# Two attention layers per image: global with relative positions, windowed with registers

A Trainium2 kernel in raw Bass, and a series of changes to it. Each change is traced through the code, then its result is given.

The kernel takes 16 images through a global attention layer with relative positions (layer 0) and a windowed attention layer with register tokens (layer 1). Every engine walks the same list of stages from `before_loop`, a `Fori` loop over `block_stages`, and `after_loop`, so one image's layer 1 overlaps another image's layer 0. `plan` attaches side jobs to the steps of a main stage: `rel` for position terms, `stat` for normalisation sums, and `max` for softmax maxima. The tensor engine writes each job into one of three PSUM banks, and the scalar or vector engine reads it. The last `max` job of each part, the row job, transposes the maxima, the vector engine writes them to `mrow`, and the sync engine copies that row into `AR` or `A1`; semaphores counted per image order all of this.

## The inputs

The reference program's inputs, by name, type and shape:

~~~text
x: float32 [16, 32, 32, 192]
L0_conv_w_qkv: float32 [576, 192]
L0_conv_b_qkv: float32 [576]
L0_conv_w_proj: float32 [192, 192]
L0_conv_b_proj: float32 [192]
L0_conv_rel_pos_h: float32 [63, 16]
L0_conv_rel_pos_w: float32 [63, 16]
L1_conv_registers: float32 [16, 192]
L1_conv_qkv_w: float32 [576, 192]
L1_conv_qkv_b: float32 [576]
L1_conv_out_w: float32 [192, 192]
L1_conv_out_b: float32 [192]
~~~

## The kernel

This version passes the check below. Parts that the changes do not touch are left out, as marked.

~~~python
import concourse.bass as bass
from concourse import mybir
from contextlib import ExitStack
B, H, W, C = 16, 32, 32, 192
S = H * W
NH, D = 12, 16
G, GH = 3, 4
TT = S // 128
CH = C // 2
REG = 16
KW = S + 32
WIN = 7
EPS = 1e-5
BIG = 60000.0
ROWS_MAX = (96, 112)
ROWS = 113
GC = GH * D
CG = C // 32
RELS = 4
QD, VAR, SLOTS = S // 4, 4, 3
PHASES = (2 * G, G)
UNITS = (2 * G * TT, G * (TT + 1))
STEPS = (UNITS[0] * 2, G * (2 + TT * GH))
ITEMS = (GH * 4 * 2, GH * TT)
HALF_UNITS = (6, 9)
SCORES, JOBS = (4, 3), 3
JOB_BANKS = ((4, 5, 7), (3, 4, 5))
TAIL = 3
RING = 2
def is_image(image, n):
    return isinstance(image, int) and image == n
def start_row(q):
    return min(max(q - WIN // 2, 0), H - WIN)
def key_rows(qt):
    return start_row(4 * qt), start_row(4 * qt + 3) + WIN
def query_rows(kt):
    seen = [q for q in range(H) if start_row(q) <= 4 * kt + 3 and start_row(q) + WIN > 4 * kt]
    return seen[0], seen[-1] + 1
def max_jobs(layer, image, part):
    return [("max", layer, image, part, n) for n in range(ITEMS[layer] + 1)]
def rel_jobs(image, g):
    return [("rel", 0, image, g, n) for n in range(RELS)]
def stat_jobs(layer, image):
    return [("stat", layer, image, 0, n) for n in range(2)]
MOVES = ("fill", "ask")
def fill(image, phase):
    return "fill", 0, image, phase, 0
def ask(image, phase):
    return "ask", 0, image, phase, 0
def cost(job):
    return {"rel": 4, "stat": 1, "max": (7, 5)[job[1]]}[job[0]]
def evenly(jobs, first, end):
    total, at, placed = sum(cost(job) for job in jobs), 0, []
    for job in jobs:
        placed.append((first + at * (end - first) // total, job))
        at += cost(job)
    return placed
def plan(steps, placed):
    after, jobs = [[] for _ in range(steps)], []
    for place, job in sorted(placed, key=lambda p: p[0]):
        if job[0] in MOVES:
            after[place].append((0, job, None))
            continue
        before = jobs[len(jobs) - JOBS] if len(jobs) >= JOBS else None
        after[place].append((len(jobs), job, before))
        jobs.append(job)
    return after
def in_turn(*jobs):
    return plan(len(jobs), list(enumerate(jobs)))
def last_job(after):
    jobs = [job for entries in after for _, job, _ in entries if job[0] not in MOVES]
    return jobs[-1] if jobs else None
def plan_l0(image, i1, n0):
    if is_image(image, 0):
        placed = evenly(max_jobs(0, image, 1), 0, 13) + evenly(max_jobs(0, image, 2), 13, 28)
    else:
        placed = evenly(max_jobs(0, image, 2), 0, 20)
    placed += evenly(max_jobs(0, image, 3), 27, 45) + evenly(max_jobs(0, image, 4), 45, 61)
    placed += evenly(max_jobs(0, image, 5), 61, 77)
    placed += [(8 + n, job) for n, job in enumerate(rel_jobs(image, 2))]
    placed += [(16 * p - 33, ask(image, p)) for p in (3, 4, 5)] + [(16 * p - 32, fill(image, p)) for p in (3, 4, 5)]
    if i1 is not None:
        placed += evenly(max_jobs(1, i1, 0), 13, 32) + evenly(max_jobs(1, i1, 1), 77, 94)
    if n0 is not None:
        placed += [(40 + 10 * n, job) for n, job in enumerate(stat_jobs(0, n0))]
    return plan(STEPS[0], placed)
def plan_l1(image, i0, n0):
    last = [(65 + 5 * n, job) for n, job in enumerate(stat_jobs(1, i0) if i0 is not None else [])]
    if n0 is None:
        placed = evenly(max_jobs(1, image, 2), 34 if i0 is None else 5, 62)
        return plan(STEPS[1], placed + last + (evenly(max_jobs(1, image, 1), 0, 28) if i0 is None else []))
    placed = evenly(max_jobs(1, image, 2), 0, 25)
    placed += [(2 + n, job) for n, job in enumerate(rel_jobs(n0, 0))]
    placed += [(0, ask(n0, 0)), (5, fill(n0, 0)), (6, ask(n0, 1)), (6, fill(n0, 1))]
    placed += [(24 + n, job) for n, job in enumerate(rel_jobs(n0, 1))]
    placed += [(28, ask(n0, 2)), (28, fill(n0, 2))]
    placed += evenly(max_jobs(0, n0, 0) + max_jobs(0, n0, 1), 25, STEPS[1] - TAIL)
    return plan(STEPS[1], placed + last)
def first_phases(image, *more):
    first = max_jobs(0, image, 0)
    return in_turn(*[ask(image, p) for p in range(SLOTS)], *rel_jobs(image, 0), fill(image, 0), fill(image, 1),
                   *first[:20], *rel_jobs(image, 1), fill(image, 2), *first[20:], *more)
def block_stages(i0, i1, n0):
    if i1 is not None:
        yield "prep", 1, i1, []
    if i0 is not None:
        if n0 is not None:
            yield "stats", 0, n0, []
        yield "main", 0, i0, plan_l0(i0, i1, n0)
        yield "out", 0, i0, []
    else:
        yield "jobs", 1, i1, in_turn(*max_jobs(1, i1, 0))
    if n0 is not None:
        yield "prep", 0, n0, []
    if i0 is not None:
        yield "stats", 1, i0, []
    if i1 is not None:
        yield "main", 1, i1, plan_l1(i1, i0, n0)
        yield "out", 1, i1, []
    else:
        yield "jobs", 0, n0, first_phases(n0, *max_jobs(0, n0, 1), *stat_jobs(1, i0))
def before_loop():
    yield "stats", 0, 0, []
    yield "jobs", 0, 0, in_turn(*stat_jobs(0, 0))
    yield "prep", 0, 0, []
    yield "jobs", 0, 0, first_phases(0)
    yield from block_stages(0, None, 1)
def after_loop():
    yield from block_stages(B - 1, B - 2, None)
    yield from block_stages(None, B - 1, None)
def attention_kernel(nc, x, wqkv0, bqkv0, wo0, bo0, relh, relw, regs, wqkv1, bqkv1, wo1, bo1, out):
    F32, F16 = mybir.dt.float32, mybir.dt.float16
    ALU, ACT, AX = mybir.AluOpType, mybir.ActivationFunctionType, mybir.AxisListType
    WQKV, BQKV, WO, BO = (wqkv0, wqkv1), (bqkv0, bqkv1), (wo0, wo1), (bo0, bo1)
# ... lines 135 to 137 left out
    with ctx:
        def sb(name, shape, dt=F32):
            return ctx.enter_context(nc.sbuf_tensor(name, shape, dt))
        def sem(name):
            return ctx.enter_context(nc.semaphore(name))
        def sems(name):
            return [sem(f"{name}_l0"), sem(f"{name}_l1")]
        AR = sb("AR", [128, SLOTS, VAR, 2, GH, QD], F16)
        K0 = sb("K0", [128, NH, S], F16)
        A1, K1 = sb("A1", [128, NH, S], F16), sb("K1", [128, NH, KW], F16)
        queries = nc.dram_tensor("queries", (G, 2, D, 4, GH, QD), F16).ap()
        biases = nc.dram_tensor("biases", (G, 2, 32, 2, 4, GH, QD), F16).ap()
        mid = nc.dram_tensor("mid", (B, 128, TT, C), F32).ap()
        V = [sb(f"V{n}", [128, TT, NH, D + 1]) for n in range(2)]
# ... lines 152 to 159 left out
        HI = flat[:, 0:G * S // 2].bitcast(F16).rearrange("p (g n) -> p g n", g=G)
        LO = flat[:, G * S // 2:G * S].bitcast(F16).rearrange("p (g n) -> p g n", g=G)
        WT = [sb(f"WT{n}", [CH + 1, 2, 3 * C]) for n in range(2)]
        WOT = [sb(f"WOT{n}", [CH + 1, 2, C]) for n in range(2)]
        ident = sb("ident", [128, 128])
        gmat = sb("gmat", [CH, CH])
        Z = sb("Z", [128, 2, 2, 48, 4], F16)
        QA = sb("QA", [128, 2, GH, QD], F16)
        relhi, rello = (xn[:, n, :].bitcast(F16).rearrange("p (k h q) -> p k h q", k=2, h=GH) for n in range(2))
        xsum = sb("xsum", [128, 2, C])
        xsq = sb("xsq", [128, C])
        onecol = sb("onecol", [128, 1])
        st = sb("st", [CH, 2, 2])
        gs = sb("gs", [CH, 2, 2])
        nrm = sb("nrm", [CH, 4, 2])
        epsc = sb("epsc", [CH, 2])
        negh = sb("negh", [CH, 2])
        scratch = sb("scratch", [CH, 5])
        negone = sb("negone", [CH, 2])
        mx = sb("mx", [128, ITEMS[0] // 2, 2])
        mxc = [sb("mxc0", [128, ITEMS[0] // 2]), sb("mxc1", [128, ITEMS[1]])]
        mrow = [sb("mrow0", [ITEMS[0] // 2, SLOTS, 128], F16), sb("mrow1", [ITEMS[1], G, 128], F16)]
        rcp = sb("rcp", [128, 2, 4, NH])
        wnat = flat[0:GC, 0:9 * C].rearrange("p (m c) -> p m c", m=9)
        wonat = flat[0:GC, 9 * C:12 * C].rearrange("p (m c) -> p m c", m=3)
        rtab = flat[0:63, 12 * C:12 * C + 256].rearrange("p (k c) -> p k c", k=2)
        rnat = flat[:, 12 * C + 256:13 * C + 256]
        flip = flat[0:63, 14 * C + 64:14 * C + 127]
        oneh = probs[0:32, 0, :, :].bitcast(F16).rearrange("p m n -> p (m n)").rearrange("p (m n) -> p m n", m=4)
        mask = probs[0:32, 1, :, :].bitcast(F16).rearrange("p m n -> p (m n)").rearrange("p (m n) -> p m n", m=4)
        ones = xres[0:1, :, :].bitcast(F16).rearrange("p t c -> p (t c)")[:, 0:KW]
        rhi = xres[0:GC, 4, 0:48].bitcast(F16).rearrange("p (g n) -> p g n", g=G)
# ... lines 192 to 194 left out
        P = ctx.enter_context(nc.psum_tensor("P", [128, 8, 512], F32))
        def banks(a, n, rows=128):
            return P[0:rows, a:a + n, :].rearrange("p b n -> p (b n)")
        xin_in, xres_in = sem("xin_in"), sem("xres_in")
        pool_steps = sems("pool_steps")
        stat_done = sems("stat_done")
        stat_used = sems("stat_used")
        nb_done = sems("nb_done")
        xT_done = sems("xT_done")
        xn_act, xn_dve = sems("xn_act"), sems("xn_dve")
        qk_done = sems("qk_done")
        hi_done, lo_done = sems("hi_done"), sems("lo_done")
        v_done = sems("v_done")
        vc_done = sems("vc_done")
        q_in = [sem(f"q_in_set{k}") for k in range(2)]
        k_in = [[sem(f"k_in_l{m}_set{k}") for k in range(2)] for m in range(2)]
        rel_done, relhi_done, rello_done = sem("rel_done"), sem("relhi_done"), sem("rello_done")
        queries_out = [sem(f"queries_out{g}") for g in range(G)]
        biases_out = [sem(f"biases_out{g}") for g in range(G)]
        qa_in = [sem(f"qa_in{g}") for g in range(G)]
        ar_in = [sem(f"ar_in{p}") for p in range(PHASES[0])]
        ones_done, ones_again = sems("ones_done"), sem("ones_again")
        mid_out, mid_in = sem("mid_out"), sem("mid_in")
        smax_done = sems("smax_done")
        smax_used = sems("smax_used")
        comb_done = sem("comb_done")
        mrow_in = [[sem(f"mrow_in{p}_l{n}") for p in range(PHASES[n])] for n in range(2)]
        st_done = sems("st_done")
        p_done = sems("p_done")
        pv_done = sems("pv_done")
        o_done = sems("o_done")
        ot_done = sems("ot_done")
        rcp_done = sems("rcp_done")
        on_done = sems("on_done")
        ob_done = sems("ob_done")
        obc_done = sems("obc_done")
        y_done = sems("y_done")
        res_done = sems("res_done")
        out_in = sem("out_in")
        PER_ITEMS = [PHASES[n] * (ITEMS[n] + 1) for n in range(2)]
        PER_Q, PER_K, PER_QA, PER_AR = 12 * 16, 12 * 16, 4 * 16, 6 * 16
        PER_QUERIES, PER_BIASES = 8 * 16, 4 * 16
        PER_MROW = (VAR * 16, 16)
        SUM_STEPS, POOL_STEPS = 3 * TT - 2, 3 * TT - 2 + 5
        ROWS_IN, KEYS_IN = (4 + NH - 1 + 12) * 16, 4 * 16
        w_in = sems("w_in")
        tab_in = sem("tab_in")
        scratch_zero = sem("scratch_zero")
        consts_done = sem("consts_done")
        rows_done = sem("rows_done")
        rows_in, keys_in = sem("rows_in"), sem("keys_in")
        onehot_done = sem("onehot_done")
# ... lines 247 to 258 left out
        def qk_cols(t, k):
            return t[:, 0:2 * C].rearrange("p (g k c) -> p g k c", g=G, k=2)[:, :, k, :]
        def run_stages(eng, stage):
            for s in before_loop():
                stage(*s)
            with eng.Fori(1, B - 1) as i:
                for s in block_stages(i, i - 1, i + 1):
                    stage(*s)
            for s in after_loop():
                stage(*s)
        def consumed(job):
            kind, layer, image, part, n = job
            if kind == "rel":
                return rello_done, (image * G + part) * RELS + n + 1
            if kind == "stat":
                return stat_used[layer], image * 2 + n + 1
            return smax_used[layer], image * PER_ITEMS[layer] + part * (ITEMS[layer] + 1) + n + 1
        def rel_view(bank, n, operand):
            table, part = n // 2, 8 * (n % 2)
            t = operand[:, table, :, :].rearrange("p h (l w) -> p h l w", w=16)
            if table == 0:
                return bank.rearrange("p (l h w) -> p h l w", l=8, h=GH), t[:, :, part:part + 8, :]
            return bank.rearrange("p (w h l) -> p h l w", w=8, h=GH), t[:, :, :, part:part + 8]
        def rows_to_operands(queue, L, im, part, copies, done, take_wait=None):
            def wait(ready, groups):
                queue.wait_ge(ready[L], im * G + groups)
                if take_wait:
                    take_wait((hi_done, lo_done).index(ready) + (0 if groups == 1 else 2))
            for k, (lo, hi) in enumerate(((0, 1), (1, G))):
                for n, (dst, r, src) in enumerate(copies):
                    if n == 0:
                        wait(hi_done, hi)
                    elif src is LO and copies[n - 1][2] is HI:
                        wait(lo_done, hi)
                    for j in range(GH):
                        row = part * GC + D * j
                        queue.dma_start(dst[r:r + D, GH * lo + j:GH * hi:GH, 0:S],
                                        src[row:row + D, lo:hi, :]).then_inc(done[k], 16)
        def blocked(t):
            return t.rearrange("p (v l w) -> p l v w", v=2, w=16)
        def as_image(t):
            return t.rearrange("p (l v w) -> p l v w", v=2, w=16)
        @block.sync
        def _(sp):
            sp.dma_start(xin[:], x_t[0]).then_inc(xin_in, 16)
            for n in range(2):
# ... lines 305 to 314 left out
                if n == 0:
                    for k, t in enumerate((relh, relw)):
                        for copy in range(8):
                            sp.dma_start(rtab[:, k, copy * D:(copy + 1) * D], t).then_inc(tab_in, 16)
# ... lines 319 to 321 left out
            def static_keys():
                sp.wait_ge(onehot_done, 1)
                for r, n in ((0, 0), (1, 0), (32, 1), (33, 1)):
                    sp.dma_start(K0[r:r + 2 * D - 1:2, :, :],
                                 oneh[0:D, n:n + 1, :].broadcast_to((D, NH, S))).then_inc(keys_in, 16)
            def static_rows():
                sp.wait_ge(rows_done, 1)
                for r, n in ((48, 0), (80, 1)):
                    sp.dma_start(K1[r:r + 32, :, 0:S],
                                 oneh[:, 2 + n:3 + n, :].broadcast_to((32, NH, S))).then_inc(rows_in, 16)
                    sp.dma_start(A1[r:r + 32, :, :],
                                 mask[:, n:n + 1, :].broadcast_to((32, NH, S))).then_inc(rows_in, 16)
                for h in range(NH):
                    sp.dma_start(K1[112:113, h, :], ones).then_inc(rows_in if h < NH - 1 else out_in, 16)
                sp.wait_ge(regkv_done, 1)
                for r, src in ((0, rhi), (16, rlo), (32, rhi)):
                    for j in range(GH):
                        sp.dma_start(K1[r:r + D, j:NH:GH, S:KW], src[D * j:D * j + D, :, :]).then_inc(rows_in, 16)
            def query_blocks(im, g):
                sp.wait_ge(queries_out[g], (im + 1) * PER_QUERIES)
                for a in range(4):
                    sp.dma_start(QA[32 * a:32 * a + 32, g % 2, :, :],
                                 queries[g, :, :, a, :, :].rearrange("s d h n -> (s d) h n")).then_inc(qa_in[g], 16)
            def biases_away(im, g):
                for s, (t, ready) in enumerate(((relhi, relhi_done), (rello, rello_done))):
                    sp.wait_ge(ready, (im * G + g + 1) * RELS)
                    for table in range(2):
                        sp.dma_start(biases[g, table, :, s].rearrange("k a h n -> k a (h n)"),
                                     t[:, table, :, :]).then_inc(biases_out[g], 16)
            def fill_slot(im, p):
                g, half = p // 2, p % 2
                if p >= SLOTS:
                    sp.wait_ge(st_done[0], im * STEPS[0] + (p - SLOTS + 1) * STEPS[0] // PHASES[0])
                else:
                    sp.wait_ge(biases_out[g], (im + 1) * PER_BIASES)
                for table in range(2):
                    for b in range(2):
                        rows_ = biases[g, table, D * b:D * b + D, :, 2 * half:2 * half + 2, :, :]
                        rows_ = rows_.rearrange("k s a h n -> (k s) (a h n)")
                        same = slice(2 * b, 2 * b + 2) if table == 0 else slice(b, VAR, 2)
                        sp.dma_start(AR[32 * table:32 * table + 32, p % SLOTS, same, :, :, :],
                                     rows_.unsqueeze(1).broadcast_to((32, 2, 2 * GH * QD))).then_inc(ar_in[p], 16)
            def operands_out(im):
                for g in range(G):
                    if g == 1:
                        query_blocks(im, 0)
                    if g == 1 and is_image(im, 0):
                        static_keys()
                    for s, (t, ready) in enumerate(((HI, hi_done), (LO, lo_done))):
                        sp.wait_ge(ready[0], im * G + g + 1)
                        for j in range(GH):
                            sp.dma_start(queries[g, s, :, :, j, :],
                                         t[D * j:D * j + D, g, :].rearrange("d (a n) -> d a n", a=4)
                                         ).then_inc(queries_out[g], 16)
            def moves(job):
                what, layer, image, part, n = job
                if what == "fill":
                    fill_slot(image, part)
                    if part in (0, 2):
                        query_blocks(image, part // 2 + 1)
                    if part == 1 and is_image(image, 0):
                        static_rows()
                if what == "rel" and n == RELS - 1:
                    biases_away(image, part)
                if what == "max" and n == ITEMS[layer]:
                    sp.wait_ge(*consumed(job))
                    if layer == 0:
                        for v in range(VAR):
                            sp.dma_start(AR[96:97, part % SLOTS, v, :, :, :],
                                         mrow[0][:, part % SLOTS, :]).then_inc(mrow_in[0][part], 16)
                    else:
                        sp.dma_start(A1[ROWS_MAX[1]:ROWS_MAX[1] + 1, GH * part:GH * part + GH, :],
                                     mrow[1][:, part, :]).then_inc(mrow_in[1][part], 16)
            def stage(kind, L, im, after):
                if kind == "prep":
                    if L == 0:
                        filled = im * PER_AR
                        for p in range(0 if is_image(im, 0) else PHASES[0]):
                            sp.wait_ge(ar_in[p], filled)
                        operands_out(im)
                    else:
                        rows_to_operands(sp, L, im, 0, ((A1, 0, HI), (A1, 16, HI), (A1, 32, LO)), q_in)
                if kind == "main" and L == 0 and not is_image(im, B - 1):
                    if not is_image(im, 0):
                        sp.wait_ge(out_in, im * 16)
                    sp.dma_start(xin[:], x_t[im + 1]).then_inc(xin_in, 16)
                for step, entries in enumerate(after):
                    if kind == "main" and L == 0 and step == STEPS[0] // G:
                        if is_image(im, 0):
                            sp.wait_ge(rows_in, ROWS_IN)
# ... lines 412 to 418 left out
                    for _, job, _ in entries:
                        moves(job)
                    if kind == "main" and L == 1 and step == STEPS[1] // 2:
                        seen = min(im + 3, B) if isinstance(im, int) else im + 3
                        moved, stored = seen * 4, im * 16 + 16
# ... lines 424 to 427 left out
                        sp.dma_start(xin[:], mid[im]).then_inc(mid_in, 16)
                if kind == "out" and L == 0:
                    sp.wait_ge(res_done[0], im * 4 + 4)
                    sp.dma_start(mid[im], xres[:]).then_inc(mid_out, 16)
                if kind == "out" and L == 1:
                    sp.wait_ge(res_done[1], im * 4 + 4)
                    sp.dma_start(out_t[im], xin[:]).then_inc(out_in, 16)
# ... lines 435 to 437 left out
        def _(pool):
            step = [0]
            def chained(ins):
                step[0] += 1
                ins.then_inc(pool_chain, 1)
                pool.wait_ge(pool_chain, step[0])
# ... lines 444 to 464 left out
            def static_rows():
                for n, v in ((0, 1.0), (1, 1.0), (2, BIG), (3, BIG)):
                    chained(nc.gpsimd.memset(oneh[:, n, :], v))
                    edge, parts = (16, VAR) if n < 2 else (W, 1)
                    for v in range(parts):
                        o = oneh[:, n, v * edge * edge:(v + 1) * edge * edge].rearrange("p (a b) -> p a b", b=edge)
                        pat = [[-1, edge], [0, edge]] if n % 2 == 0 else [[0, edge], [-1, edge]]
                        chained(nc.gpsimd.affine_select(out=o, in_=o, compare_op=ALU.is_equal, fill=0.0, base=0,
                                                        pattern=pat, channel_multiplier=1))
                    if n == 1:
                        chained(nc.gpsimd.memset(scratch[:, 4:5], 0.0))
                        nc.gpsimd.memset(scratch[:, 4:5], 0.0).then_inc(onehot_done, 1)
                        pool.wait_ge(onehot_done, 1)
                R = WIN // 2
                for n in range(2):
                    chained(nc.gpsimd.memset(mask[:, n, :], 0.0))
                    m = mask[:, n, :].rearrange("p (a b) -> p a b", b=W)
                    def select(lo, hi, base, step_q, cm):
                        sub = m[:, lo:hi, :] if n == 0 else m[:, :, lo:hi]
                        pat = [[step_q, hi - lo], [0, W]] if n == 0 else [[0, H], [step_q, hi - lo]]
                        chained(nc.gpsimd.affine_select(out=sub, in_=sub, compare_op=ALU.is_ge, fill=-BIG,
                                                        base=base, pattern=pat, channel_multiplier=cm))
                    select(0, R + 1, WIN - 1, 0, -1)
                    select(H - R - 1, H, WIN - H, 0, 1)
                    select(R + 1, H - R - 1, R - (R + 1), -1, 1)
                    select(R + 1, H - R - 1, R + (R + 1), 1, -1)
                nc.gpsimd.memset(ones, 1.0).then_inc(rows_done, 1)
                pool.wait_ge(rows_done, 1)
            def take_wait(n=4):
                nc.gpsimd.tensor_tensor(scratch[:, n:n + 1], negone[:, 0:1], negone[:, 1:2], ALU.mult)
            def statistics(L, im):
                tt, step = nc.gpsimd.tensor_tensor, [0]
                def counted(ins):
                    step[0] += 1
                    ins.then_inc(pool_steps[L], 1)
                def wait_steps():
                    pool.wait_ge(pool_steps[L], im * POOL_STEPS + step[0])
# ... lines 502 to 548 left out
            def copy(out_, in_, scale=1.0):
                return nc.scalar.activation(out_, in_, ACT.Copy, scale=scale)
# ... lines 551 to 565 left out
            def rows_moved():
                while prepared:
                    pl, pi = prepared.pop()
                    for g in range(G if pl == 0 else 0):
                        act.wait_ge(queries_out[g], (pi + 1) * PER_QUERIES)
                    for k in range(2):
                        if pl == 1:
                            act.wait_ge(q_in[k], (pi + 1) * PER_Q)
                        act.wait_ge(k_in[pl][k], (pi + 1) * PER_K)
# ... lines 575 to 633 left out
            def high_parts(entries, L):
                for at, job, _ in entries:
                    if job[0] == "ask":
                        ask_queries(job[2], job[3])
                    if job[0] == "rel":
                        act.wait_ge(rel_done, consumed(job)[1])
                        src, dst = rel_view(P[:, JOB_BANKS[L][at % JOBS], :], job[4], relhi)
                        copy(dst, src).then_inc(relhi_done, 1)
            def ask_queries(im, p):
                g, half = p // 2, p % 2
                act.wait_ge(queries_out[g], (im + 1) * PER_QUERIES)
                src = queries[g, :, :, 2 * half:2 * half + 2, :, :].rearrange("s d a h n -> (s d) (a h n)")
                for r, rows_ in ((64, 2 * D), (97, D)):
                    act.dma_start(AR[r:r + rows_, p % SLOTS, :, :, :, :],
                                  src[0:rows_, :].unsqueeze(1).broadcast_to((rows_, VAR, 2 * GH * QD))
                                  ).then_inc(ar_in[p], 16)
            def phase_out(im, p):
                half = p % 2
                rows_moved()
                act.wait_ge(pv_done[0], im * UNITS[0] + TT * (p + 1))
                copy(as_image(oraw[:, p // 2, half * 512:(half + 1) * 512]),
                     blocked(P[:, 6, :])).then_inc(o_done[0], 1)
            def local_out(im, g, half):
                rows_moved()
                act.wait_ge(pv_done[1], im * UNITS[1] + g * (TT + 1) + HALF_UNITS[half])
                copy(oraw[:, g, half * 512:(half + 1) * 512], P[:, 6 + half, :]).then_inc(o_done[1], 1)
            run_stages(act, stage)
        @block.vector
        def _(dve):
            V_ = nc.vector
            V_.memset(xn[CH:CH + 1, :, :], 1.0)
            V_.memset(P[:, 6:8, :], 0.0)
            V_.memset(K0[96:97, :, :], 1.0)
            V_.memset(K1[0:64, :, S:KW], 0.0)
            V_.memset(K1[64:112, :, S:KW], 0.0)
            for n in range(2):
                V_.memset(V[n][:, :, :, D:D + 1], 1.0)
            V_.memset(Z[:], 0.0)
            V_.memset(vreg[:], 0.0).then_inc(dve_set, 1)
            dve.wait_ge(dve_set, 1)
            for j in range(GH):
                V_.memset(vreg[32 * j:32 * j + REG, :, 32 * j + D:32 * j + D + 1], 1.0).then_inc(dve_set, 1)
            dve.wait_ge(tab_done, 1)
            for k in range(2):
                V_.tensor_copy(ktmp[:, k, 0:63], P[:, 4 + k, 0:63]).then_inc(tabhi_done, 1)
            dve.wait_ge(tabhi_done, 2)
            for a in range(4):
                r = slice(32 * a, 32 * a + 32)
                for k, second in ((0, a // 2), (1, a % 2)):
                    y = slice(16 - 16 * second, 63 - 16 * second)
                    V_.tensor_copy(Z[r, k, 0, 0:47, a], P[r, 4 + k, y])
                    V_.tensor_tensor(Z[r, k, 1, 0:47, a], P[r, 4 + k, y], ktmp[r, k, y], ALU.subtract)
            V_.tensor_copy(regT[0:CH, :, :], P[0:CH, 4:6, 128:256]).then_inc(regT_done, 1)
            dve.wait_ge(reg_done, 1)
            V_.tensor_copy(rhi, P[0:GC, 0:G, 0:32]).then_inc(reghi_done, 1)
            dve.wait_ge(reghi_done, 1)
            V_.tensor_tensor(rlo, P[0:GC, 0:G, 0:32], rhi, ALU.subtract)
            for j in range(GH):
                r = slice(32 * j, 32 * j + 32)
                last = V_.tensor_copy(vreg[r, :, 32 * j:32 * j + D],
                                      P[r, 3, 0:C].rearrange("p (g c) -> p g c", g=G)[:, :, D * j:D * j + D])
            last.then_inc(regkv_done, 1)
            def low_parts(entries, L):
                for at, job, _ in entries:
                    what, layer, image, part, n = job
                    used, value = consumed(job)
                    bank = P[:, JOB_BANKS[L][at % JOBS], :]
                    if what == "rel":
                        dve.wait_ge(relhi_done, value)
                        (src, high), (_, low) = rel_view(bank, n, relhi), rel_view(bank, n, rello)
                        V_.tensor_tensor(low, src, high, ALU.subtract).then_inc(used, 1)
                    if what == "stat":
                        dve.wait_ge(stat_done[layer], value)
                        V_.tensor_copy((st, gs)[n][:].rearrange("p a b -> p (a b)"),
                                       bank[0:CH, 0:4]).then_inc(used, 1)
                    if what == "max":
                        dve.wait_ge(smax_done[layer], value)
                        if n == ITEMS[layer]:
                            slot = part % SLOTS if layer == 0 else part
                            rows_ = ITEMS[0] // 2 if layer == 0 else ITEMS[1]
                            V_.tensor_scalar(mrow[layer][:, slot, :], bank[0:rows_, 0:128], -1.0, None,
                                             ALU.mult).then_inc(used, 1)
                        elif layer == 0:
                            V_.reduce_max(mx[:, n // 2, n % 2:n % 2 + 1], bank, AX.X).then_inc(used, 1)
                            if n == ITEMS[0] - 1:
                                dve.wait_ge(used, value)
                                V_.tensor_reduce(mxc[0][:], mx[:], AX.X, ALU.max).then_inc(comb_done, 1)
                        else:
                            lo, hi = key_rows(n % TT)
                            V_.reduce_max(mxc[1][:, n:n + 1], bank[:, 0:W * (hi - lo) + REG],
                                          AX.X).then_inc(used, 1)
            def stage(kind, L, im, after):
                if kind == "prep":
                    dve.wait_ge(nb_done[L], im + 1)
                    for half in range(2):
                        dve.wait_ge(xT_done[L], im * 4 + 2 * half + 2)
                        dst, src = xn[0:CH, 1, 512 * half:512 * half + 512], P[0:CH, 2 + half, :]
                        if L == 0:
                            dst, src = blocked(dst), as_image(src)
                        V_.tensor_scalar(dst, src, nrm[:, 2, 1:2], nrm[:, 3, 1:2],
                                         ALU.mult, ALU.add).then_inc(xn_dve[L], 1)
                    for m, b in enumerate((6, 4, 0)):
                        dve.wait_ge(hi_done[L], im * G + m + 1)
                        V_.tensor_tensor(LO[:, m, :], banks(b, 2), HI[:, m, :],
                                         ALU.subtract).then_inc(lo_done[L], 1)
                for entries in after:
                    low_parts(entries, L)
                if kind == "out":
                    dve.wait_ge(pv_done[L], im * UNITS[L] + UNITS[L])
                    for q in range(2):
                        dve.wait_ge(ot_done[L], im * TT + 4 * q + 4)
                        src = P[:, 4 * q:4 * q + 4, 0:NH * 32].rearrange("p t (h r) -> p t h r", r=32)
                        V_.reciprocal(rcp[:, q, :, :], src[:, :, :, D]).then_inc(rcp_done[L], 1)
                        dve.wait_ge(rcp_done[L], im * 2 + q + 1)
                        V_.tensor_tensor(onorm[:, 4 * q:4 * q + 4, :].rearrange("p t (h d) -> p t h d", h=NH),
                                         src[:, :, :, 0:D],
                                         rcp[:, q, :, :].unsqueeze(3).broadcast_to((128, 4, NH, D)),
                                         ALU.mult).then_inc(on_done[L], 1)
                    acc = xres if L == 0 else xin
                    if L == 0:
                        dve.wait_ge(xres_in, im * 16 + 16)
                    else:
                        dve.wait_ge(mid_in, im * 16 + 16)
                    for b in range(4):
                        dve.wait_ge(y_done[L], im * 4 + b + 1)
                        y = P[:, 4 + b, 0:2 * C].rearrange("p (t c) -> p t c", t=2)
                        V_.tensor_tensor(acc[:, 2 * b:2 * b + 2, :], y, acc[:, 2 * b:2 * b + 2, :],
                                         ALU.add).then_inc(res_done[L], 1)
            run_stages(dve, stage)
        @block.tensor
        def _(pe):
            mm = nc.tensor.matmul
            def chunks(out_, lhs, rhs):
                mm(out_, lhs(CH, 0), rhs(CH, 0), start=True, stop=False)
                return mm(out_, lhs(CH + 1, 1), rhs(CH + 1, 1), start=False, stop=True)
# ... lines 769 to 790 left out
            chunks(P[:, 3, 0:C], lambda k, s: regT[0:k, s, :],
                   lambda k, s: WT[1][0:k, s, 2 * C:3 * C]).then_inc(reg_done, 1)
            pe.wait_ge(regkv_done, 1)
            def project(L, im):
# ... lines 795 to 826 left out
            def y_read():
                while unread_y:
                    yl, yi = unread_y.pop()
                    pe.wait_ge(res_done[yl], yi * 4 + 4)
            def banks_read(k):
                for ql, qi in unread_qkv:
                    if k == 0:
                        pe.wait_ge(lo_done[ql], qi * G + G)
                    else:
                        pe.wait_ge(vc_done[ql], qi * 4 + 2 * k)
                if k == 2:
                    unread_qkv.clear()
            def run_job(bank, job, before):
# ... lines 840 to 842 left out
                if what == "stat":
                    if n == 0:
                        pe.wait_ge(pool_steps[layer], image * POOL_STEPS + SUM_STEPS)
                        for c in range(2):
                            for k in range(2):
                                last = mm(bank[0:CH, 2 * c + k:2 * c + k + 1], xsum[:, k, c * CH:(c + 1) * CH],
                                          onecol[:], start=True, stop=True)
                    else:
                        pe.wait_ge(*consumed(job[:4] + (0,)))
                        last = mm(bank[0:CH, 0:4], gmat[:], st[:].rearrange("p a b -> p (a b)"),
                                  start=True, stop=True)
                    last.then_inc(stat_done[layer], 1)
                    return
                if what == "rel":
# ... lines 857 to 862 left out
                    for b in range(8):
                        line = 8 * (n % 2) + b
                        rhs = q[:, :, :, line] if table else q[:, :, line, :]
                        for s in range(2):
                            lhs = Z[:, table, s, 15 - line:47 - line, :].rearrange("p x a -> p (x a)")
                            last = mm(bank[:, 64 * b:64 * b + 64], lhs, rhs, start=(s == 0), stop=(s == 1))
                    last.then_inc(rel_done, 1)
                    return
                if n == 0 and layer == 0:
                    if part in (0, 2):
                        pe.wait_ge(k_in[0][part // 2], (image + 1) * PER_K)
                    if is_image(image, 0):
                        pe.wait_ge(keys_in, KEYS_IN)
                    pe.wait_ge(ar_in[part], (image + 1) * PER_AR)
                if n == 0 and layer == 1 and part < 2:
                    pe.wait_ge(q_in[part], (image + 1) * PER_Q)
                    pe.wait_ge(k_in[1][part], (image + 1) * PER_K)
                if n == ITEMS[layer]:
                    if layer == 0:
                        pe.wait_ge(comb_done, image * PHASES[0] + part + 1)
                        last = nc.tensor.transpose(bank[0:ITEMS[0] // 2, 0:128], mxc[0][:], ident[:])
                    else:
                        pe.wait_ge(*consumed(job[:4] + (n - 1,)))
                        last = nc.tensor.transpose(bank[0:ITEMS[1], 0:128], mxc[1][:], ident[:])
                elif layer == 0:
                    c, j, q, half = n // 16, n // 4 % 4, n // 2 % 2, n % 2
                    h = GH * (part // 2) + j
                    for v in (2 * half, 2 * half + 1):
                        last = mm(bank[:, QD * (v % 2):QD * (v % 2) + QD],
                                  AR[0:ROWS_MAX[0], part % SLOTS, v, c, j, 128 * q:128 * q + 128],
                                  K0[0:ROWS_MAX[0], h, QD * v:QD * v + QD], start=True, stop=True)
                else:
                    h, qt = GH * part + n // TT, n % TT
                    lo, hi = key_rows(qt)
                    cols = W * (hi - lo)
                    lhs = A1[0:ROWS_MAX[1], h, 128 * qt:128 * qt + 128]
                    mm(bank[:, 0:cols], lhs, K1[0:ROWS_MAX[1], h, W * lo:W * hi], start=True, stop=True)
                    last = mm(bank[:, cols:cols + REG], lhs, K1[0:ROWS_MAX[1], h, S:S + REG], start=True, stop=True)
                last.then_inc(smax_done[layer], 1)
            def run_jobs(entries, L):
                for at, job, before in entries:
                    if job[0] not in MOVES:
                        banks_read(2)
                        run_job(P[:, JOB_BANKS[L][at % JOBS], :], job, before)
            def jobs_read(after):
                job = last_job(after)
                if job:
                    pe.wait_ge(*consumed(job))
            def attend_global(im, after):
                y_read()
                if is_image(im, 0):
                    pe.wait_ge(rows_in, ROWS_IN)
                    pe.wait_ge(out_in, 16)
                def use(u):
                    p, kt = u // TT, u % TT
                    pe.wait_ge(p_done[0], im * STEPS[0] + 2 * u + 2)
                    if u == 0:
                        banks_read(2)
                    elif kt == 0:
                        pe.wait_ge(o_done[0], im * PHASES[0] + p)
                    for j in range(GH):
                        last = mm(P[32 * j:32 * j + D + 1, 6, :], V[0][:, kt, GH * (p // 2) + j, :],
                                  probs[:, u % RING, j, :], start=(kt == 0), stop=(kt == TT - 1))
                    last.then_inc(pv_done[0], 1)
# ... lines 927 to 1044 left out
_INS = ["x", "L0_conv_w_qkv", "L0_conv_b_qkv", "L0_conv_w_proj", "L0_conv_b_proj", "L0_conv_rel_pos_h",
        "L0_conv_rel_pos_w", "L1_conv_registers", "L1_conv_qkv_w", "L1_conv_qkv_b", "L1_conv_out_w",
        "L1_conv_out_b"]
def kernel(**inputs):
# ... lines 1049 to 1054 left out
    for name in _INS:
        a = _np.ascontiguousarray(inputs[name])
        arrays[f"in_{name}_dram"] = a
        args.append(nc.dram_tensor(f"in_{name}_dram", a.shape, _mybir.dt.from_np(a.dtype), kind="ExternalInput").ap())
    out = nc.dram_tensor("out_0_dram", (B, H, W, C), _mybir.dt.float32, kind="ExternalOutput").ap()
# ... lines 1060 to 1063 left out
~~~

## The check

Each version is built for the chip and then run in the instruction-level simulator with its race detector on. The run must end, and the outputs must be finite and agree with the reference within bounds. A version can fail by a data race (a PSUM bank conflict among them), a semaphore race, a deadlock, NaN or inf, wrong values, a read of memory that it has not written, or a refusal by the build. The simulator fills memory that was never written with NaN and refuses most reads of bytes that still belong to an earlier tile.

## Change 1, to the kernel above

~~~diff
--- before.py
+++ after.py
@@ -55,9 +55,22 @@
         placed.append((first + at * (end - first) // total, job))
         at += cost(job)
     return placed
+def is_row(job):
+    return job[0] == "max" and job[4] == ITEMS[job[1]]
+def rows_later(placed):
+    for at in [n for n, (_, job) in enumerate(placed) if is_row(job)][::-1]:
+        to, passed = at, 0
+        while passed < 2 and to + 1 < len(placed):
+            follower = placed[to + 1][1]
+            if placed[to + 1][0] > placed[at][0] + 2 or is_row(follower) or follower[1] == 1 and placed[at][1][1] == 1 and follower[0] == "max":
+                break
+            to, passed = to + 1, passed + (follower[0] not in MOVES)
+        row = placed.pop(at)
+        placed.insert(to, (placed[to - 1][0] if to > at else row[0], row[1]))
+    return placed
 def plan(steps, placed):
     after, jobs = [[] for _ in range(steps)], []
-    for place, job in sorted(placed, key=lambda p: p[0]):
+    for place, job in rows_later(sorted(placed, key=lambda p: p[0])):
         if job[0] in MOVES:
             after[place].append((0, job, None))
             continue
@@ -176,7 +189,7 @@
         negh = sb("negh", [CH, 2])
         scratch = sb("scratch", [CH, 5])
         negone = sb("negone", [CH, 2])
-        mx = sb("mx", [128, ITEMS[0] // 2, 2])
+        mx = sb("mx", [128, 2, ITEMS[0] // 2, 2])
         mxc = [sb("mxc0", [128, ITEMS[0] // 2]), sb("mxc1", [128, ITEMS[1]])]
         mrow = [sb("mrow0", [ITEMS[0] // 2, SLOTS, 128], F16), sb("mrow1", [ITEMS[1], G, 128], F16)]
         rcp = sb("rcp", [128, 2, 4, NH])
@@ -215,8 +228,8 @@
         ar_in = [sem(f"ar_in{p}") for p in range(PHASES[0])]
         ones_done, ones_again = sems("ones_done"), sem("ones_again")
         mid_out, mid_in = sem("mid_out"), sem("mid_in")
-        smax_done = sems("smax_done")
-        smax_used = sems("smax_used")
+        smax_done, row_done = sems("smax_done"), sems("row_done")
+        smax_used, row_used = sems("smax_used"), sems("row_used")
         comb_done = sem("comb_done")
         mrow_in = [[sem(f"mrow_in{p}_l{n}") for p in range(PHASES[n])] for n in range(2)]
         st_done = sems("st_done")
@@ -231,7 +244,7 @@
         y_done = sems("y_done")
         res_done = sems("res_done")
         out_in = sem("out_in")
-        PER_ITEMS = [PHASES[n] * (ITEMS[n] + 1) for n in range(2)]
+        PER_ITEMS = [PHASES[n] * ITEMS[n] for n in range(2)]
         PER_Q, PER_K, PER_QA, PER_AR = 12 * 16, 12 * 16, 4 * 16, 6 * 16
         PER_QUERIES, PER_BIASES = 8 * 16, 4 * 16
         PER_MROW = (VAR * 16, 16)
@@ -272,7 +285,9 @@
                 return rello_done, (image * G + part) * RELS + n + 1
             if kind == "stat":
                 return stat_used[layer], image * 2 + n + 1
-            return smax_used[layer], image * PER_ITEMS[layer] + part * (ITEMS[layer] + 1) + n + 1
+            if is_row(job):
+                return row_used[layer], image * PHASES[layer] + part + 1
+            return smax_used[layer], image * PER_ITEMS[layer] + part * ITEMS[layer] + n + 1
         def rel_view(bank, n, operand):
             table, part = n // 2, 8 * (n % 2)
             t = operand[:, table, :, :].rearrange("p h (l w) -> p h l w", w=16)
@@ -707,17 +722,17 @@
                         V_.tensor_copy((st, gs)[n][:].rearrange("p a b -> p (a b)"),
                                        bank[0:CH, 0:4]).then_inc(used, 1)
                     if what == "max":
-                        dve.wait_ge(smax_done[layer], value)
+                        dve.wait_ge((row_done if is_row(job) else smax_done)[layer], value)
                         if n == ITEMS[layer]:
                             slot = part % SLOTS if layer == 0 else part
                             rows_ = ITEMS[0] // 2 if layer == 0 else ITEMS[1]
                             V_.tensor_scalar(mrow[layer][:, slot, :], bank[0:rows_, 0:128], -1.0, None,
                                              ALU.mult).then_inc(used, 1)
                         elif layer == 0:
-                            V_.reduce_max(mx[:, n // 2, n % 2:n % 2 + 1], bank, AX.X).then_inc(used, 1)
+                            V_.reduce_max(mx[:, part % 2, n // 2, n % 2:n % 2 + 1], bank, AX.X).then_inc(used, 1)
                             if n == ITEMS[0] - 1:
                                 dve.wait_ge(used, value)
-                                V_.tensor_reduce(mxc[0][:], mx[:], AX.X, ALU.max).then_inc(comb_done, 1)
+                                V_.tensor_reduce(mxc[0][:], mx[:, part % 2, :, :], AX.X, ALU.max).then_inc(comb_done, 1)
                         else:
                             lo, hi = key_rows(n % TT)
                             V_.reduce_max(mxc[1][:, n:n + 1], bank[:, 0:W * (hi - lo) + REG],
@@ -898,7 +913,7 @@
                     lhs = A1[0:ROWS_MAX[1], h, 128 * qt:128 * qt + 128]
                     mm(bank[:, 0:cols], lhs, K1[0:ROWS_MAX[1], h, W * lo:W * hi], start=True, stop=True)
                     last = mm(bank[:, cols:cols + REG], lhs, K1[0:ROWS_MAX[1], h, S:S + REG], start=True, stop=True)
-                last.then_inc(smax_done[layer], 1)
+                last.then_inc((row_done if is_row(job) else smax_done)[layer], 1)
             def run_jobs(entries, L):
                 for at, job, before in entries:
                     if job[0] not in MOVES:
~~~

The change lets each row-maximum job run up to two jobs later, gives those jobs their own `row_done` and `row_used` semaphores, and keeps `mx` in two halves chosen by `part % 2`. Two things are to be checked: whether every delayed row still fills `mrow` before its phase waits on `mrow_in`, and whether `mx` and `mxc` are rewritten only after their earlier readers finish.

In `rows_later` a row stops at a follower with `placed[to + 1][0] > placed[at][0] + 2`, so it moves at most two steps. Layer 0 phase p begins at step 16p. The rows of parts 3, 4 and 5 sit at 44, 60 and 76 and pass at most two jobs, to 45, 61 and at most 77, ahead of 48, 64 and 80. Image 0's part 1 goes from 12 to 13, ahead of 16. Layer 1 phase 2 begins at step 68: in the loop its row goes from 24 to 25, and without `n0` but with `i0` the row at 60 meets `stat` at 65 and stays. The other rows precede their phases by at least five steps or run in an earlier stage.

`tensor_reduce` reads half `part % 2` of `mx`, and any layer 0 item that overtakes a layer 0 row writes the other half. Before part p+2 returns to the half, the vector engine has waited on `row_done` for part p, whose transpose waited on `comb_done`. That wait also precedes the next `tensor_reduce` into `mxc[0]`, at item 31 of part p+1. A layer 1 row passes no layer 1 `max` job, so `mxc[1]` is covered likewise.

Verdict: it passes the check.

Result: the version passed the check.

## Change 2, to the kernel above

~~~diff
--- before.py
+++ after.py
@@ -77,7 +77,7 @@
         placed = evenly(max_jobs(0, image, 2), 0, 20)
     placed += evenly(max_jobs(0, image, 3), 27, 45) + evenly(max_jobs(0, image, 4), 45, 61)
     placed += evenly(max_jobs(0, image, 5), 61, 77)
-    placed += [(8 + n, job) for n, job in enumerate(rel_jobs(image, 2))]
+    placed += [(8 + 3 * n, job) for n, job in enumerate(rel_jobs(image, 2))]
     placed += [(16 * p - 33, ask(image, p)) for p in (3, 4, 5)] + [(16 * p - 32, fill(image, p)) for p in (3, 4, 5)]
     if i1 is not None:
         placed += evenly(max_jobs(1, i1, 0), 13, 32) + evenly(max_jobs(1, i1, 1), 77, 94)
@@ -90,9 +90,9 @@
         placed = evenly(max_jobs(1, image, 2), 34 if i0 is None else 5, 62)
         return plan(STEPS[1], placed + last + (evenly(max_jobs(1, image, 1), 0, 28) if i0 is None else []))
     placed = evenly(max_jobs(1, image, 2), 0, 25)
-    placed += [(2 + n, job) for n, job in enumerate(rel_jobs(n0, 0))]
-    placed += [(0, ask(n0, 0)), (5, fill(n0, 0)), (6, ask(n0, 1)), (6, fill(n0, 1))]
-    placed += [(24 + n, job) for n, job in enumerate(rel_jobs(n0, 1))]
+    placed += [(2 + 3 * n, job) for n, job in enumerate(rel_jobs(n0, 0))]
+    placed += [(0, ask(n0, 0)), (11, fill(n0, 0)), (12, ask(n0, 1)), (12, fill(n0, 1))]
+    placed += [(17 + 3 * n, job) for n, job in enumerate(rel_jobs(n0, 1))]
     placed += [(28, ask(n0, 2)), (28, fill(n0, 2))]
     placed += evenly(max_jobs(0, n0, 0) + max_jobs(0, n0, 1), 25, STEPS[1] - TAIL)
     return plan(STEPS[1], placed + last)
@@ -373,12 +373,13 @@
                             sp.dma_start(queries[g, s, :, :, j, :],
                                          t[D * j:D * j + D, g, :].rearrange("d (a n) -> d a n", a=4)
                                          ).then_inc(queries_out[g], 16)
+                query_blocks(im, 1)
             def moves(job):
                 what, layer, image, part, n = job
                 if what == "fill":
                     fill_slot(image, part)
-                    if part in (0, 2):
-                        query_blocks(image, part // 2 + 1)
+                    if part == 2:
+                        query_blocks(image, 2)
                     if part == 1 and is_image(image, 0):
                         static_rows()
                 if what == "rel" and n == RELS - 1:
~~~

The change spaces the `rel` jobs three steps apart, moves the first fills and asks to match, and issues `query_blocks(im, 1)` at the end of `operands_out`. Two things are to be checked: whether that load of `QA` half 1 starts only after the half's earlier readers finish, and whether each group's last `rel` job and `biases_away` precede the `fill_slot` that waits on `biases_out`.

`query_blocks` writes half `g % 2`, and group 1 alone uses half 1, so its earlier readers are the previous image's `rel` matmuls of group 1. After that group's last job, the sync engine's `biases_away` waited for `rello_done` at `(im * G + g + 1) * RELS`. The subtraction that raises it waited on `relhi_done`, and the copy that raises that waited on `rel_done`. These waits precede the next `operands_out` on the sync engine, so the matmuls are over. The load also waits on `queries_out[1]`, 128 per image, fed by eight DMAs issued earlier in the same function.

Group 0 now has its `rel` jobs at steps 2, 5, 8 and 11, with `fill(n0, 0)` also at 11. `sorted` keeps equal keys in list order and the `rel` entries are added first, so `biases_away` issues four DMAs, 64 counts, before `fill_slot` waits for 64 per image. `fill(n0, 1)`, at 12, needs the same group. Group 1 ends at 26, ahead of `fill(n0, 2)` at 28. `first_phases` lists groups 0 and 1 ahead of their fills. Group 2 ends at 17, ahead of `fill(image, 4)` at 32, the first to read its biases. Fills 3 to 5 wait on `st_done` instead of `biases_out`, so any wait on `biases_out[2]` lies in lines left out, which the change does not touch.

Verdict: it passes the check.

Result: the version passed the check.

## Change 3, on top of change 1

~~~diff
--- before.py
+++ after.py
@@ -722,7 +722,7 @@
                         V_.tensor_copy((st, gs)[n][:].rearrange("p a b -> p (a b)"),
                                        bank[0:CH, 0:4]).then_inc(used, 1)
                     if what == "max":
-                        dve.wait_ge((row_done if is_row(job) else smax_done)[layer], value)
+                        dve.wait_ge(smax_done[layer], value)
                         if n == ITEMS[layer]:
                             slot = part % SLOTS if layer == 0 else part
                             rows_ = ITEMS[0] // 2 if layer == 0 else ITEMS[1]
~~~

The change makes the vector engine wait on `smax_done` before every `max` job, row jobs included, while the tensor engine still signals row transposes on `row_done`. Two things are to be checked: whether the row value from `consumed`, applied to `smax_done`, guarantees that the transpose has written `bank`, and whether `mxc` is rewritten only after the row transpose has read it.

`consumed` gives a row the value `image * PHASES[layer] + part + 1`, which is 1 for layer 0, image 0, part 0. On `smax_done[0]` the vector engine has already waited for 32, at item 31 of that part, so the row's wait holds nothing. The transpose raises `row_done`, on which no engine now waits.

In `first_phases(0)` this row follows 4 `rel` jobs, 20 items, 4 `rel` jobs and 12 items, so its index is 40 and 40 % 3 selects bank 5. The transpose waits for `comb_done`, raised by `tensor_reduce`; the next vector instruction is the `tensor_scalar` that reads `bank[0:rows_, 0:128]`, 16 partitions. Write and read are both released there with no order between them, in one quadrant of one bank. The Trainium skill's PSUM page says two engines there at once collide; the read can also fetch old scores.

`mxc` does hold. Its next writer waits on `smax_done` for an item issued after the transpose, and the skill's TensorE page has matmuls complete in program order. The race is on bank 5.

Verdict: it fails with a data race.

Result: the version failed with a data race.

~~~text
PsumBankConflict: PSUM bank conflict (core 0): PE WRITE(P) and the earlier DVE READ(P) both use PSUM bank 5, partitions 0-31, and nothing orders them: the earlier instruction is DVE instruction #87 and engine PE is only synchronized with DVE instructions through #86. Two engines may not access one 2048-byte PSUM bank within the same 32-partition quadrant at the same time, reads included and whether or not their bytes overlap (here partitions 0-15 on DVE and 0-15 on PE): the bank is one single-ported RAM per partition and the hardware does not arbitrate. On trn2 the NEFF runs to completion and NRT reports TRAINIUM_NC_ERROR_TYPE_PSUM_COLLISION (NRT_EXEC_COMPLETED_WITH_ERR, code 1004), a colliding read can return corrupted data and a colliding Activation or DVE write is mostly dropped; measured for every pairing of a PE write, an Activation read or write and a DVE read or write in one block, clean across quadrants and across banks. Order the two with a semaphore wait, or put them on different banks. (neuron-cc's scheduler fences such pairs, in a pass concourse does not run; Tile serializes the accesses to each PSUM bank.)
[cut]
~~~

## Change 4, on top of change 1

~~~diff
--- before.py
+++ after.py
@@ -90,7 +90,7 @@
         placed = evenly(max_jobs(0, image, 2), 0, 20)
     placed += evenly(max_jobs(0, image, 3), 27, 45) + evenly(max_jobs(0, image, 4), 45, 61)
     placed += evenly(max_jobs(0, image, 5), 61, 77)
-    placed += [(8 + n, job) for n, job in enumerate(rel_jobs(image, 2))]
+    placed += [(8 + 3 * n, job) for n, job in enumerate(rel_jobs(image, 2))]
     placed += [(16 * p - 33, ask(image, p)) for p in (3, 4, 5)] + [(16 * p - 32, fill(image, p)) for p in (3, 4, 5)]
     if i1 is not None:
         placed += evenly(max_jobs(1, i1, 0), 13, 32) + evenly(max_jobs(1, i1, 1), 77, 94)
@@ -103,9 +103,9 @@
         placed = evenly(max_jobs(1, image, 2), 34 if i0 is None else 5, 62)
         return plan(STEPS[1], placed + last + (evenly(max_jobs(1, image, 1), 0, 28) if i0 is None else []))
     placed = evenly(max_jobs(1, image, 2), 0, 25)
-    placed += [(2 + n, job) for n, job in enumerate(rel_jobs(n0, 0))]
-    placed += [(0, ask(n0, 0)), (5, fill(n0, 0)), (6, ask(n0, 1)), (6, fill(n0, 1))]
-    placed += [(24 + n, job) for n, job in enumerate(rel_jobs(n0, 1))]
+    placed += [(2 + 3 * n, job) for n, job in enumerate(rel_jobs(n0, 0))]
+    placed += [(0, ask(n0, 0)), (11, fill(n0, 0)), (12, ask(n0, 1)), (12, fill(n0, 1))]
+    placed += [(17 + 3 * n, job) for n, job in enumerate(rel_jobs(n0, 1))]
     placed += [(28, ask(n0, 2)), (28, fill(n0, 2))]
     placed += evenly(max_jobs(0, n0, 0) + max_jobs(0, n0, 1), 25, STEPS[1] - TAIL)
     return plan(STEPS[1], placed + last)
@@ -388,12 +388,13 @@
                             sp.dma_start(queries[g, s, :, :, j, :],
                                          t[D * j:D * j + D, g, :].rearrange("d (a n) -> d a n", a=4)
                                          ).then_inc(queries_out[g], 16)
+                query_blocks(im, 1)
             def moves(job):
                 what, layer, image, part, n = job
                 if what == "fill":
                     fill_slot(image, part)
-                    if part in (0, 2):
-                        query_blocks(image, part // 2 + 1)
+                    if part == 2:
+                        query_blocks(image, 2)
                     if part == 1 and is_image(image, 0):
                         static_rows()
                 if what == "rel" and n == RELS - 1:
~~~

The change spaces the `rel` jobs three steps apart, moves the first fills and asks to match, and issues `query_blocks(im, 1)` at the end of `operands_out`. Two things are to be checked: whether `rows_later`, applied to the respaced entries, still places each row before its phase waits on `mrow_in`, and whether `QA` half 1 is loaded only after its earlier readers finish.

The limit `placed[to + 1][0] > placed[at][0] + 2` still stands in `rows_later`. In `plan_l1` with `n0`, group 1's `rel` jobs are at 17, 20, 23 and 26, so the row at 24 passes an item at 25 and the last `rel` at 26. It lands at 26, ahead of phase 2 at step 68. Without `n0` but with `i0` the row at 60 meets `stat` at 65, beyond 62, and stays. In `plan_l0` the `rel` jobs are at 8, 11, 14 and 17. Part 2's row passes none of them, image 0's part 1 row still goes from 12 to 13, ahead of 16, and the rows of parts 3 to 5 reach 45, 61 and at most 77, ahead of 48, 64 and 80.

Half 1 of `QA` carries group 1 only, so its earlier readers are the previous image's `rel` matmuls of that group. `biases_away` made the sync engine wait for `rello_done` after the last of them, and `rello_done` follows `relhi_done`, which follows `rel_done`. The new call stands behind that wait on the same engine. It takes its data after `queries_out[1]` gains 8 × 16 = 128 from DMAs already issued in `operands_out`.

Verdict: it passes the check.

Result: the version passed the check.
